# A change to a kernel

A Trainium2 kernel in raw Bass. Each change is traced through the code before it is run; then its result is given, and at the end why.

## The inputs

From the reference program:

~~~python
kernel_name = 'mk_gps_d1_gnn_r8_d19ee9'
~~~

The reference program's inputs, by name, type and shape:

~~~text
x: float32 [2500, 256]
src: int32 [80000]
dst: int32 [80000]
edge_type_8: int32 [80000]
L0_gnn_basis: float32 [4, 256, 256]
L0_gnn_comp: float32 [8, 4]
L0_gnn_loop_weight: float32 [256, 256]
L0_gnn_bias_param: float32 [256]
L0_mix_Wq: float32 [256, 256]
L0_mix_Wkv: float32 [512, 256]
L0_mix_Wproj: float32 [256, 256]
L0_mix_bproj: float32 [256]
L0_ffn_ln1_w: float32 [256]
L0_ffn_ln2_w: float32 [256]
L0_ffn_wq: float32 [256, 256]
L0_ffn_wk: float32 [128, 256]
L0_ffn_wv: float32 [128, 256]
L0_ffn_wo: float32 [256, 256]
L0_ffn_router_w: float32 [8, 256]
L0_ffn_w1: float32 [8, 682, 256]
L0_ffn_w2: float32 [8, 256, 682]
L0_ffn_w3: float32 [8, 682, 256]
~~~

## The kernel

This version passes the check below. Parts that the changes do not touch are left out, as marked.

~~~python
import math
import concourse.bass as bass
import numpy as np
from concourse import mybir
from contextlib import ExitStack
F32, F32R, I32, U32 = mybir.dt.float32, mybir.dt.float32r, mybir.dt.int32, mybir.dt.uint32
ALU, ACT, AX = mybir.AluOpType, mybir.ActivationFunctionType, mybir.AxisListType
P = 128
NODES, C, EDGES = 2500, 256, 80000
K2 = C // P
TILES = math.ceil(NODES / P)
LAST = NODES - (TILES - 1) * P
# ... lines 13 to 24 left out
NE, HID = 8, 682
# ... lines 26 to 44 left out
class Memory:
# ... lines 46 to 51 left out
    def sem(self, name):
        return self.ctx.enter_context(self.nc.semaphore(f"{self.stage}_{name}"))
# ... lines 54 to 69 left out
def stage_projections(nc, t, keep):
    with ExitStack() as ctx:
# ... lines 72 to 91 left out
        const_loaded, pad_zero, x_loaded = m.sem("const_loaded"), m.sem("pad_zero"), m.sem("x_loaded")
        basis_loaded, dense_loaded = m.sem("basis_loaded"), m.sem("dense_loaded")
        stats_step, std_ready = m.sem("stats_step"), m.sem("std_ready")
        mix_step, rel_split, w_hi_ready, w_lo_ready = m.sem("mix_step"), m.sem("rel_split"), m.sem("w_hi_ready"), m.sem("w_lo_ready")
        ones_ready = m.sem("ones_ready")
        xn_ready, transposed, hi_ready, lo_ready = (m.sem(n) for n in ("xn_ready", "transposed", "hi_ready", "lo_ready"))
        chunk_done, h_by_act, h_by_dve = m.sem("chunk_done"), m.sem("h_by_act"), m.sem("h_by_dve")
        h_stored = [m.sem(f"h_stored{s}") for s in range(2)]
        relu_done, k_exp_ready, q_exp_ready = m.sem("relu_done"), m.sem("k_exp_ready"), m.sem("q_exp_ready")
        kv_ready, qb_ready, context_done, context_kept = (m.sem(n) for n in ("kv_ready", "qb_ready", "context_done", "context_kept"))
        block = ctx.enter_context(nc.Block())
        PAIRS = (TILES - 2) // 2
        CHUNKS = 6
# ... lines 105 to 127 left out
        def _(act):
# ... lines 129 to 135 left out
            nc.scalar.activation(w_hi[:, :, H_COLS:WIDE], dense[:, :, :], ACT.Copy).then_inc(w_hi_ready, 1)
            for r in range(RELS):
                act.wait_ge(mix_step, BASES * (r + 1))
                nc.scalar.activation(w_hi[:, :, r * C:(r + 1) * C], rel[:, r % 2, :, :], ACT.Copy).then_inc(w_hi_ready, 1)
            def hi(n, s):
                act.wait_ge(transposed, n + 1)
                nc.scalar.activation(x_hi[s][:, :, :], psum_t[s][:, 0:C].rearrange("p (k c) -> p k c", k=K2), ACT.Copy).then_inc(hi_ready, 1)
# ... lines 143 to 146 left out
            def tile(n, s, use):
                first = isinstance(n, int) and n == 0
                last = isinstance(n, int) and n == TILES - 1
                at = 2 * s
                for j, c in enumerate((0, 2)):
# ... lines 152 to 154 left out
                    nc.scalar.activation(h_out[:, s, c, :], banks[(at + c) % 4][:, :], ACT.Copy).then_inc(h_by_act, 1)
# ... lines 156 to 168 left out
        def _(pe):
# ... lines 170 to 182 left out
            def chunk(n, s, c):
                if not (isinstance(n, int) and n == 0 and c < 4):
                    if c in (0, 4):
                        pe.wait_ge(h_by_act, n * 2 + (c == 4))
                    elif c in (1, 5):
# ... lines 188 to 193 left out
            def tile(n, s, use):
                first = isinstance(n, int) and n == 0
                last = isinstance(n, int) and n == TILES - 1
# ... lines 197 to 220 left out
        def _(dve):
# ... lines 222 to 232 left out
            def normalise(n, s):
                nc.vector.tensor_scalar(xn[:, s, :], residual[:, bass.ds(n, 1), :].rearrange("p a c -> p (a c)"), mv[:, bass.ds(n, 1), 0],
                                        rstd[:, bass.ds(n, 1)], ALU.subtract, ALU.mult).then_inc(xn_ready, 1)
            def lo(n, s):
                dve.wait_ge(hi_ready, n + 1)
                nc.vector.tensor_tensor(x_lo[s][:, :, :], psum_t[s][:, 0:C].rearrange("p (k c) -> p k c", k=K2), x_hi[s][:, :, :].bitcast(F32),
                                        ALU.subtract).then_inc(lo_ready, 1)
            normalise(0, 0)
            dve.wait_ge(w_hi_ready, 1)
            nc.vector.tensor_tensor(w_lo[:, :, H_COLS:WIDE], dense[:, :, :], w_hi[:, :, H_COLS:WIDE].bitcast(F32), ALU.subtract).then_inc(w_lo_ready, 1)
            dve.wait_ge(basis_loaded, 16 * (BASES + 1))
            for r in range(RELS):
# ... lines 245 to 253 left out
                nc.vector.tensor_tensor(w_lo[:, :, r * C:(r + 1) * C], rel[:, r % 2, :, :], w_hi[:, :, r * C:(r + 1) * C].bitcast(F32),
                                        ALU.subtract).then_inc(w_lo_ready, 1)
            def tile(n, s, use):
                first = isinstance(n, int) and n == 0
                last = isinstance(n, int) and n == TILES - 1
# ... lines 259 to 292 left out
def stage_edges(nc, t, keep):
    with ExitStack() as ctx:
# ... lines 295 to 308 left out
        edges_loaded, targets_loaded, iota_made, prep, spread = (m.sem(n) for n in ("edges_loaded", "targets_loaded", "iota_made", "prep", "spread"))
        extremes_ready, worst_found, flag_ready, ready, numbers_stored = (m.sem(n) for n in ("extremes_ready", "worst_found", "flag_ready", "ready", "numbers_stored"))
        slot_filled, gathered, group_used = m.sem("slot_filled"), m.sem("gathered"), m.sem("group_used")
        gather_turns = m.sem("gather_turns")
        wide_ready, wide_used, wide_added = m.sem("wide_ready"), m.sem("wide_used"), m.sem("wide_added")
# ... lines 314 to 369 left out
        def _(dve):
# ... lines 371 to 378 left out
            nc.vector.tensor_tensor(in_window[:, :].rearrange("p (g e) -> p g e", e=GROUP), dst_f[:, :].rearrange("p (g e) -> p g e", e=GROUP),
                                    base_f[:, :].unsqueeze(2).to_broadcast([P, GROUPS, GROUP]), ALU.subtract).then_inc(prep, 1)
# ... lines 381 to 443 left out
def span_order():
    order = [("hot", LOOPED)]
# ... lines 446 to 464 left out
    before = None
    for m in range(SPAN_HEADS):
# ... lines 467 to 479 left out
        for i in range(steps):
# ... lines 481 to 487 left out
            elif m:
# ... lines 489 to 494 left out
def stage_spans(nc, t, keep):
    with ExitStack() as ctx:
# ... lines 497 to 504 left out
        gates_T = late_h[:, :, :].rearrange("p a c -> p (a c)")[0:NE, 0:BANK]
# ... lines 506 to 511 left out
        router = m.sb("router", [P, K2, NE])
        router_hi, router_lo = m.sb("router_hi", [P, K2, NE], F32R), m.sb("router_lo", [P, K2, NE], F32R)
        logits, top, probs_e, index_u = m.sb("logits", [P, SPAN, NE]), m.sb("top", [P, SPAN, NE]), m.sb("probs_e", [P, SPAN, NE]), m.sb("index_u", [P, SPAN, NE], U32)
        index, gates = logits, top
        hit = m.sb("hit", [P, 2, SPAN, NE])
# ... lines 517 to 545 left out
        slot_filled = [m.sem(f"slot_filled{s}") for s in range(RING)]
        gathered = [m.sem(f"gathered{s}") for s in range(RING)]
        gather_turns, hot_ready, summed, added = (m.sem(n) for n in ("gather_turns", "hot_ready", "summed", "added"))
        proj_loaded, v_weights_loaded, weights_loaded, wo_loaded = (
            m.sem(n) for n in ("proj_loaded", "v_weights_loaded", "weights_loaded", "wo_loaded"))
        rope_loaded = m.sem("rope_loaded")
        q_copied, q_turned, q_T_ready, attended, den_step, attn_ready, attn_turned, attn_T_ready, mixed, mix_added = (
            m.sem(n) for n in ("q_copied", "q_turned", "q_T_ready", "attended", "den_step", "attn_ready", "attn_turned", "attn_T_ready", "mixed", "mix_added"))
        ready, cleared, wv_hi_ready, wv_lo_ready = (m.sem(n) for n in ("ready", "cleared", "wv_hi_ready", "wv_lo_ready"))
        agg_turned, agg_added, norm_step, z_ready, squared, h_ready, h_turned, hi_ready, lo_ready, v_done, v_kept = (
            m.sem(n) for n in ("agg_turned", "agg_added", "norm_step", "z_ready", "squared", "h_ready", "h_turned", "hi_ready",
                               "lo_ready", "v_done", "v_kept"))
        late_squared, late_h_ready, late_turned, late_hi_ready, late_lo_ready = (
            m.sem(n) for n in ("late_squared", "late_h_ready", "late_turned", "late_hi_ready", "late_lo_ready"))
        late_stored, logits_done, peak_taken, exps_ready, gates_ready, gates_turned, gates_kept, gates_stored = (
            m.sem(n) for n in ("late_stored", "logits_done", "peak_taken", "exps_ready", "gates_ready", "gates_turned", "gates_kept", "gates_stored"))
        w_hi_ready, w_lo_ready, projected, rotated_ready, doubled, part_hi, part_lo = (
            m.sem(n) for n in ("w_hi_ready", "w_lo_ready", "projected", "rotated_ready", "doubled", "part_hi", "part_lo"))
        max_done, max_free, max_step, turned, maxima_ready = (m.sem(n) for n in ("max_done", "max_free", "max_step", "turned", "maxima_ready"))
        score_done, score_free, probs_free, y_ready, out_done, out_step, out_free = (
            m.sem(n) for n in ("score_done", "score_free", "probs_free", "y_ready", "out_done", "out_step", "out_free"))
# ... lines 567 to 616 left out
        def _(act):
# ... lines 618 to 626 left out
            nc.scalar.activation(mask[:, :], const[:, MASK:MASK + P], ACT.Copy)
            nc.scalar.activation(mask_T[:, :], const[:, MASK_T:MASK_T + P], ACT.Copy)
            nc.scalar.activation(ident_r[:, :], const[:, IDENT:IDENT + P], ACT.Copy).then_inc(ready, 1)
            act.wait_ge(v_weights_loaded, 64)
            nc.scalar.activation(router_hi[:, :, :], router[:, :, :], ACT.Copy)
            nc.scalar.activation(wv_hi[:, :, :], raw_w[:, 0, :, :], ACT.Copy).then_inc(wv_hi_ready, 1)
# ... lines 633 to 636 left out
            def mix(i, s):
                n = i * RING + s
                act.wait_ge(q_turned, n)
                nc.scalar.activation(q_row, row_of(q_all, n), ACT.Copy).then_inc(q_copied, 1)
                act.wait_ge(q_turned, n + 1)
                nc.scalar.activation(q_T, pq[:, 0:C].rearrange("p (k c) -> p k c", k=K2), ACT.Copy).then_inc(q_T_ready, 1)
                act.wait_ge(attn_turned, n + 1)
                nc.scalar.activation(attn_T, pq[:, C:2 * C].rearrange("p (k c) -> p k c", k=K2), ACT.Copy).then_inc(attn_T_ready, 1)
            def split_hi(number, place):
                if number >= 2:
                    act.wait_ge(projected, number - 1)
                nc.scalar.activation(w_hi[number % 2][:, :, :], raw_w[:, place, :, :], ACT.Copy).then_inc(w_hi_ready, 1)
            def parts(number, scale, outputs):
                act.wait_ge(doubled, number + 1)
                for out in outputs:
                    ins = nc.scalar.activation(out, p_b[0:out.shape[0], :], ACT.Copy, scale=scale)
# ... lines 653 to 660 left out
            def take_hi(out, weight, done, ready, j):
                for s in range(2):
                    act.wait_ge(done, j * 2 + s + 1)
                    for k in range(K2):
                        ins = nc.scalar.activation(out[:, k, s * C:(s + 1) * C].rearrange("p (t c) -> p t c", t=2),
                                                   p_max[s][:, :].rearrange("p (t k c) -> p t k c", t=2, k=K2)[:, :, k, :], ACT.Copy, scale=weight[:, k:k + 1])
                    ins.then_inc(ready, 1)
            def keep_values(j):
                act.wait_ge(v_done, j + 1)
                for kv in range(NKV):
                    ins = nc.scalar.activation(v[:, kv, j * SPAN:(j + 1) * SPAN, 0:HD],
                                               p_max[0][:, :].rearrange("p (t a c) -> p t a c", t=SPAN, a=NKV)[:, :, kv, :], ACT.Copy)
# ... lines 673 to 679 left out
            def take_maxima(m):
                act.wait_ge(turned, m + 1)
                nc.scalar.activation(q_max[m % NKV][HD:HD + 2, :], p_b[HD:HD + 2, :], ACT.Copy).then_inc(maxima_ready, 1)
            def keep_sum(m):
                act.wait_ge(probs_free, steps_before(m + 1) + 2)
                act.wait_ge(out_done, m * SPAN)
                nc.scalar.activation(y_T[:, :], p_y[0:HD + 1, :], ACT.Copy).then_inc(y_ready, 1)
# ... lines 687 to 703 left out
            def late_gates(j):
                act.wait_ge(gates_turned, j + 1)
                nc.scalar.activation(gates_T, p_max[1][0:NE, :], ACT.Copy).then_inc(gates_kept, 1)
                act.wait_ge(gates_kept, j + 1)
                act.dma_start(keep["gate_rows"][:, j * BANK:(j + 1) * BANK], gates_T).then_inc(gates_stored, 16)
            over_spans(act, mix, lambda i, s: None, {
                "rope": load_rope, "key_weights": lambda j, kv: split_hi(j * PROJECTIONS + kv, kv * (1 + PER_KV)),
# ... lines 711 to 713 left out
                "weights": lambda m: split_hi(number_of(m), place_of(m)),
# ... lines 715 to 720 left out
        def _(pe):
# ... lines 722 to 849 left out
            def late_logits(j):
                pe.wait_ge(late_lo_ready, j * 2 + 2)
                for n in range(SPAN):
                    tile = slice(n * P, (n + 1) * P)
                    ins = split_product(nc, p_max[0][:, n * NE:(n + 1) * NE], [late_hi[:, k, tile] for k in range(K2)], [late_lo[:, k, tile] for k in range(K2)],
                                        [router_hi[:, k, :] for k in range(K2)], [router_lo[:, k, :] for k in range(K2)], True, True)
                ins.then_inc(logits_done, 1)
            def late_gates(j):
                pe.wait_ge(gates_ready, j + 1)
                for n in range(SPAN):
                    ins = nc.tensor.transpose(p_max[1][0:NE, n * P:(n + 1) * P], gates[:, n, :], ident)
# ... lines 861 to 868 left out
        def _(dve):
# ... lines 870 to 879 left out
            nc.vector.tensor_tensor(router_lo[:, :, :], router[:, :, :], router_hi[:, :, :].bitcast(F32), ALU.subtract)
            nc.vector.tensor_tensor(wv_lo[:, :, :], raw_w[:, 0, :, :], wv_hi[:, :, :].bitcast(F32), ALU.subtract).then_inc(wv_lo_ready, 1)
# ... lines 882 to 913 left out
            def split_lo(number, place):
                dve.wait_ge(w_hi_ready, number + 1)
                nc.vector.tensor_tensor(w_lo[number % 2][:, :, :], raw_w[:, place, :, :], w_hi[number % 2][:, :, :].bitcast(F32), ALU.subtract).then_inc(w_lo_ready, 1)
# ... lines 917 to 946 left out
            def normal(j):
                then(nc.vector.tensor_scalar(value[:, 0, :], mv[:, :, 1], EPS_LN, None, ALU.add))
                root(0)
                for n in range(SPAN):
                    tile = SPAN * j + n
                    nc.vector.tensor_scalar(z[:, tile, :], residual[:, tile, :], mv[:, n, 0:1], inv[:, 0, n:n + 1], ALU.subtract, ALU.mult).then_inc(z_ready, 1)
# ... lines 953 to 963 left out
            def take_lo(out, hi, weight, done, ready, j):
                for s in range(2):
                    dve.wait_ge(done, j * 2 + s + 1)
                    cols = slice(s * C, (s + 1) * C)
                    for k in range(K2):
                        ins = nc.vector.scalar_tensor_tensor(out[:, k, cols].rearrange("p (t c) -> p t c", t=2),
                                                             p_max[s][:, :].rearrange("p (t k c) -> p t k c", t=2, k=K2)[:, :, k, :], weight[:, k:k + 1],
                                                             hi[:, k, cols].bitcast(F32).rearrange("p (t c) -> p t c", t=2), ALU.mult, ALU.subtract)
# ... lines 972 to 975 left out
            def key_low(j, kv):
                dve.wait_ge(part_hi, j * PROJECTIONS + kv + 1)
                x = slice(j * BANK, (j + 1) * BANK)
                nc.vector.tensor_tensor(k_lo[kv][0:HD, x], p_b[0:HD, :], k_hi[kv][0:HD, x].bitcast(F32), ALU.subtract).then_inc(part_lo, 1)
            def query_low(m):
                dve.wait_ge(part_hi, number_of(m) + 1)
                q = q_both[m % NKV]
                nc.vector.scalar_tensor_tensor(q[HD:P, :], p_b[HD:P, :], HD ** -0.5, q[HD:P, :].bitcast(F32), ALU.mult, ALU.subtract).then_inc(part_lo, 1)
# ... lines 984 to 989 left out
            def combine_maxima(m):
                done = m * COMBINE
                dve.wait_ge(max_free, steps_before(m + 1) + 2)
                nc.vector.tensor_reduce(neg_max[:, :], neg[:, m % NKV, :, 0:m // NH + 1], AX.X, ALU.min).then_inc(max_step, 1)
                dve.wait_ge(max_step, done + 1)
                nc.vector.tensor_copy(neg_hi[:, :], neg_max[:, :]).then_inc(max_step, 1)
                dve.wait_ge(max_step, done + 2)
                dve.wait_ge(turned, m)
                nc.vector.tensor_copy(columns[:, :, HD], neg_hi[:, :].bitcast(F32)).then_inc(max_step, 1)
                nc.vector.tensor_tensor(columns[:, :, HD + 1], neg_max[:, :], neg_hi[:, :].bitcast(F32), ALU.subtract).then_inc(max_step, 1)
            def add_output(m, half):
                for n in range(2 * half, 2 * half + 2):
                    done = m * SPAN + (n + 1)
                    one = inverse[:, n % 2:n % 2 + 1]
                    dve.wait_ge(out_done, done)
                    nc.vector.reciprocal(one, outs[n % 2][:, C:C + 1]).then_inc(out_step, 1)
                    dve.wait_ge(out_step, done)
                    row = z[:, SPAN * (m // NH) + n, :]
                    nc.vector.scalar_tensor_tensor(row, outs[n % 2][:, 0:C], one, row, ALU.mult, ALU.add).then_inc(out_free, 1)
            def late_value(j):
                dve.wait_ge(late_squared, SPAN * (j + 1))
                then(nc.vector.tensor_scalar(value[:, 2, :], mean_sq[:, 1, :], 1.0 / C, EPS_RMS, ALU.mult, ALU.add))
                dve.wait_ge(out_free, SPAN * NH * (j + 1) + 2)
                span = slice(SPAN * j, SPAN * (j + 1))
                nc.vector.tensor_tensor(residual[:, span, :], residual[:, span, :], z[:, span, :], ALU.add)
            def late_rows(j):
                root(2)
                scaled_rows(j, 2, late_h, late_h_ready)
            def spread(rows):
                return rows.unsqueeze(2).to_broadcast([P, SPAN, NE])
            def late_peak(j):
                dve.wait_ge(logits_done, j + 1)
                logit = p_max[0][:, 0:SPAN * NE].rearrange("p (t e) -> p t e", e=NE)
                then(nc.vector.tensor_reduce(peak[:, :], logit, AX.X, ALU.max))
                nc.vector.tensor_tensor(logits[:, :, :], logit, spread(peak[:, :]), ALU.subtract).then_inc(peak_taken, 1)
            def late_pick(j):
                dve.wait_ge(exps_ready, j + 1)
                then(nc.vector.tensor_reduce(total[:, :], probs_e[:, :, :], AX.X, ALU.add))
                then(nc.vector.reciprocal(scale[:, :], total[:, :]))
                then(nc.vector.tensor_tensor(probs_e[:, :, :], probs_e[:, :, :], spread(scale[:, :]), ALU.mult))
                for n in range(SPAN):
                    ins = nc.vector.max(top[:, n, :], probs_e[:, n, :])
                then(ins)
                for n in range(SPAN):
                    ins = nc.vector.max_index(index_u[:, n, :], top[:, n, :], probs_e[:, n, :])
                then(ins)
                nc.vector.tensor_copy(index[:, :, :], index_u[:, :, :])
                then(nc.vector.tensor_tensor(total[:, :], top[:, :, 0], top[:, :, 1], ALU.add))
                then(nc.vector.tensor_scalar(total[:, :], total[:, :], 1e-9, None, ALU.add))
                then(nc.vector.reciprocal(scale[:, :], total[:, :]))
                then(nc.vector.tensor_tensor(pair[:, :, :], top[:, :, 0:2], scale[:, :].unsqueeze(2).to_broadcast([P, SPAN, 2]), ALU.mult))
                for one in range(2):
                    ins = nc.vector.tensor_tensor(hit[:, one, :, :], spread(index[:, :, one]), window_iota[:, 0:NE].unsqueeze(1).to_broadcast([P, SPAN, NE]), ALU.is_equal)
                then(ins)
                for one in range(2):
                    ins = nc.vector.tensor_tensor(hit[:, one, :, :], hit[:, one, :, :], spread(pair[:, :, one]), ALU.mult)
                then(ins)
                nc.vector.tensor_tensor(gates[:, :, :], hit[:, 0, :, :], hit[:, 1, :, :], ALU.add).then_inc(gates_ready, 1)
            over_spans(dve, mix, sum_, {
                "hot": lambda g: make_hot(g // RING, g % RING), "sum": lambda g: add_sum(g // RING, g % RING),
                "key_weights": lambda j, kv: split_lo(j * PROJECTIONS + kv, kv * (1 + PER_KV)), "sums": add_sums, "normal": normal,
                "value_2": second_value, "h": h_rows, "h_lo": lambda j: take_lo(h_lo, h_hi, norm_w, hi_ready, lo_ready, j),
                "key_project": key_project, "key_double": key_low,
                "weights": lambda m: split_lo(number_of(m), place_of(m)), "project": lambda m: rotate(number_of(m)),
                "double": query_low, "maxima": maxima, "combine": combine_maxima, "out": add_output,
                "late_value": late_value, "late_rows": late_rows, "late_lo": lambda j: take_lo(late_lo, late_hi, norm2_w, late_hi_ready, late_lo_ready, j),
                "late_logits": late_peak, "late_pick": late_pick})
CHUNKS = HID // P
REST = HID - CHUNKS * P
REST_SHARE = P // REST
REST_GROUPS = math.ceil(NE / REST_SHARE)
TOKENS = 500
ROUNDS = NODES // TOKENS
GROUP_STEPS = ROUNDS * CHUNKS
def stage_experts(nc, t, keep):
    with ExitStack() as ctx:
        m = Memory(nc, ctx, "experts")
        h_hi, h_lo, acc_T = keep["h_hi"], keep["h_lo"], keep["acc_T"]
        raw_up, raw_down = m.sb("raw_up", [P, 2, K2, CHUNKS * P]), m.sb("raw_down", [P, CHUNKS, C])
        up_hi, up_lo = ([m.sb(f"up_{x}{s}", [P, 2, K2, CHUNKS * P], F32R) for s in range(2)] for x in ("hi", "lo"))
        down_hi, down_lo = ([m.sb(f"down_{x}{s}", [P, CHUNKS, C], F32R) for s in range(2)] for x in ("hi", "lo"))
        gate = m.sb("gate", [P, 2, NODES])
        hidden = m.sb("hidden", [P, 3, TOKENS])
# ... lines 1073 to 1078 stand in the diff
        one_done, three_done, silu_done, multiplied, gated, hi_done, lo_done, down_done, round_done, acc_added = (
            m.sem(n) for n in ("one_done", "three_done", "silu_done", "multiplied", "gated", "hi_done", "lo_done", "down_done", "round_done", "acc_added"))
        block = ctx.enter_context(nc.Block())
        TAIL = REST_GROUPS * ROUNDS
        MAIN = NE * GROUP_STEPS
        def over_groups(eng, group, tail):
            group(0, 0, 0)
            with eng.Fori(0, (NE - 2) // 2) as i:
                group(i * 2 + 1, 1, i)
                group(i * 2 + 2, 0, i + 1)
            group(NE - 1, 1, NE // 2 - 1)
            tail()
        def over_rounds(eng, g, round_):
            round_(g, g * GROUP_STEPS, 0, 0)
            with eng.Fori(1, ROUNDS) as r:
                round_(g, g * GROUP_STEPS + r * CHUNKS, r * TOKENS, r)
        def steps_of_tail():
            for n in range(TAIL):
                yield n, MAIN + n, n % CHUNKS, (n // ROUNDS) % 2, n % ROUNDS * TOKENS
# ... lines 1098 to 1105 stand in the diff
                if isinstance(g, int) and g == 0:
                    load_tokens(TOKENS, NODES, tokens_loaded[1])
                if not (isinstance(g, int) and g <= 1):
                    sp.wait_ge(gated, (g - 1) * GROUP_STEPS)
                sp.dma_start(gate[:, s, :], keep["gate_rows"][bass.ds(g, 1), 0:NODES].rearrange("a n -> (a n)").partition_broadcast(P)).then_inc(gates_loaded[s], 16)
# ... lines 1111 to 1117 stand in the diff
                    sp.wait_ge(gated, (NE - 1) * GROUP_STEPS if j == 0 else MAIN + (j - 1) * ROUNDS)
                    for e in range(REST_SHARE):
                        top = P if e == REST_SHARE - 1 else (e + 1) * REST
                        expert = min(j * REST_SHARE + e, NE - 1)
                        sp.dma_start(gate[e * REST:top, s, :], keep["gate_rows"][expert, 0:NODES].partition_broadcast(top - e * REST)).then_inc(gates_loaded[s], 16)
            def load_tokens(start, end, loaded):
                for tensor, name in ((h_hi, "tokens_hi"), (h_lo, "tokens_lo")):
                    sp.dma_start(tensor[:, :, start:end].bitcast(F32), keep[name][:, :, start:end]).then_inc(loaded, 16)
            load_tokens(0, TOKENS, tokens_loaded[0])
            over_groups(sp, load, tail)
# ... lines 1128 to 1133 stand in the diff
                pool.sem_inc(split_turns, 1)
# ... lines 1135 to 1141 stand in the diff
                                        ALU.subtract).then_inc(weights_ready, 1)
            def tail():
                for j in range(REST_GROUPS):
                    split(NE + j, j % 2, 1)
# ... lines 1146 to 1151 stand in the diff
                    act.wait_ge(lo_done, n - 1)
                nc.scalar.activation(hidden[:, q % 3, :], psum_1[q % 3][:, 0:TOKENS], ACT.Silu).then_inc(silu_done, 1)
            def hi(n, q):
                act.wait_ge(gated, n + 1)
                if not (isinstance(n, int) and n < CHUNKS):
                    act.wait_ge(down_done, n - (CHUNKS - 1))
                nc.scalar.activation(hid_hi[:, q, :], hidden[:, q % 3, :], ACT.Copy).then_inc(hi_done, 1)
            def step(n, q):
                silu(n, q)
                if not (isinstance(n, int) and n == 0):
                    hi(n - 1, (q - 1) % CHUNKS)
            def tail():
                for _, n, q, _, _ in steps_of_tail():
                    step(n, q)
                hi(MAIN + TAIL - 1, CHUNKS - 1)
            def group(g, s, uses):
                over_rounds(act, g, lambda g, n, col, r: [step(n + c, c) for c in range(CHUNKS)])
            over_groups(act, group, tail)
        @block.tensor
        def _(pe):
            def up(n, q, s, c, col):
                if not (isinstance(n, int) and n < 2):
                    pe.wait_ge(multiplied, n - 1)
                cols, x = slice(c * P, (c + 1) * P), bass.ds(col, TOKENS)
                for w, (bank, done) in enumerate(((psum_1, one_done), (psum_3, three_done))):
                    split_product(nc, bank[q % 3][:, 0:TOKENS], [up_hi[s][:, w, k, cols] for k in range(K2)], [up_lo[s][:, w, k, cols] for k in range(K2)],
                                  [h_hi[:, k, x] for k in range(K2)], [h_lo[:, k, x] for k in range(K2)], True, True).then_inc(done, 1)
            def down(n, q, s, c, first, last, rounds):
                pe.wait_ge(lo_done, n + 1)
                if first and not (isinstance(rounds, int) and rounds == 0):
                    pe.wait_ge(acc_added, rounds)
                for k in range(K2):
                    rows = slice(k * P, (k + 1) * P)
                    ins = split_product(nc, psum_o[k][:, 0:TOKENS], [down_hi[s][:, c, rows]], [down_lo[s][:, c, rows]],
                                        [hid_hi[:, q, :]], [hid_lo[:, q, :]], first, last)
                ins.then_inc(down_done, 1)
                if last:
# ... lines 1189 to 1195 stand in the diff
                    for c in range(CHUNKS):
                        up(n + c, c, s, c, col)
                        if c >= 2:
                            down(n + (c - 2), c - 2, s, c - 2, c == 2, False, g * ROUNDS + r)
                        elif not (isinstance(n, int) and n == 0):
                            before = (1 - s) if isinstance(r, int) else s
                            down(n + (c - 2), CHUNKS - 2 + c, before, CHUNKS - 2 + c, False, c == 1, None)
                over_rounds(pe, g, round_)
            def tail():
                def tail_down(n):
                    if n < 0:
                        down(MAIN + n, CHUNKS + n, 1, CHUNKS + n, False, n == -1, None)
                    else:
# ... lines 1209 to 1215 stand in the diff
                tail_down(TAIL - 1)
            over_groups(pe, group, tail)
        @block.vector
        def _(dve):
            def add(rounds, col):
                dve.wait_ge(round_done, rounds + 1)
                for k in range(K2):
                    place = acc_T[:, k, bass.ds(col, TOKENS)]
                    ins = nc.vector.tensor_tensor(place, place, psum_o[k][:, 0:TOKENS], ALU.add)
                ins.then_inc(acc_added, 1)
            def lo(n, q):
                dve.wait_ge(hi_done, n + 1)
                nc.vector.tensor_tensor(hid_lo[:, q, :], hidden[:, q % 3, :], hid_hi[:, q, :].bitcast(F32), ALU.subtract).then_inc(lo_done, 1)
            def step(n, q, s, col):
                here = hidden[:, q % 3, :]
                dve.wait_ge(silu_done, n + 1)
                dve.wait_ge(three_done, n + 1)
                nc.vector.tensor_tensor(here, here, psum_3[q % 3][:, 0:TOKENS], ALU.mult).then_inc(multiplied, 1)
                dve.wait_ge(multiplied, n + 1)
                nc.vector.tensor_tensor(here, here, gate[:, s, bass.ds(col, TOKENS)], ALU.mult).then_inc(gated, 1)
                if not (isinstance(n, int) and n == 0):
                    lo(n - 1, (q - 1) % CHUNKS)
            def group(g, s, uses):
                dve.wait_ge(gates_loaded[s], uses * 16 + 16)
                def round_(g, n, col, r):
                    for c in range(CHUNKS):
                        if c == 2 and not (isinstance(n, int) and n == 0):
                            if isinstance(r, int):
                                add(g * ROUNDS - 1, NODES - TOKENS)
                            else:
                                add(g * ROUNDS + r - 1, col - TOKENS)
                        step(n + c, c, s, col)
                over_rounds(dve, g, round_)
            def tail():
                for i, n, q, s, col in steps_of_tail():
                    if i % ROUNDS == 0:
                        dve.wait_ge(gates_loaded[s], 16 * (NE // 2) + 16 * REST_SHARE * (i // ROUNDS // 2 + 1))
                    if i == 2:
                        add(NE * ROUNDS - 1, NODES - TOKENS)
                    if i >= 3:
                        add(NE * ROUNDS + i - 3, (i - 3) % ROUNDS * TOKENS)
                    step(n, q, s, col)
# ... lines 1258 to 1263 stand in the diff
def stage_output(nc, t, keep, out):
    with ExitStack() as ctx:
        m = Memory(nc, ctx, "output")
        residual, const, acc_T = keep["residual"], keep["const"], keep["acc_T"]
        part = [m.sb(f"part{s}", [P, K2, P]) for s in range(2)]
        rows = m.sb("rows", [P, 2, C])
        psum = [m.ps(f"turned{s}") for s in range(2)]
        part_ready, turned, rows_ready = m.sem("part_ready"), m.sem("turned"), m.sem("rows_ready")
        stored = [m.sem(f"stored{s}") for s in range(2)]
        block = ctx.enter_context(nc.Block())
        PAIRS = TILES // 2 - 1
        def over(eng, tile):
            tile(0, 0, 0, P)
            tile(1, 1, 0, P)
            with eng.Fori(1, PAIRS) as i:
                tile(i * 2, 0, i, P)
                tile(i * 2 + 1, 1, i, P)
            tile(TILES - 2, 0, PAIRS, P)
            tile(TILES - 1, 1, PAIRS, LAST)
        def opens(n):
            return isinstance(n, int) and n < 2
        @block.scalar
        def _(act):
            def tile(n, s, use, tall):
                if not opens(n):
                    act.wait_ge(turned, n - 1)
                nc.scalar.activation(part[s][:, :, 0:tall], acc_T[:, :, bass.ds(n * P, tall)], ACT.Copy).then_inc(part_ready, 1)
            over(act, tile)
        @block.tensor
        def _(pe):
            def tile(n, s, use, tall):
                pe.wait_ge(part_ready, n + 1)
                if not opens(n):
                    pe.wait_ge(rows_ready, n - 1)
                for k in range(K2):
                    ins = nc.tensor.transpose(psum[s][0:tall, k * P:(k + 1) * P], part[s][:, k, 0:tall], const[:, IDENT:IDENT + P])
                ins.then_inc(turned, 1)
            over(pe, tile)
        @block.vector
        def _(dve):
            def tile(n, s, use, tall):
                dve.wait_ge(turned, n + 1)
                if not opens(n):
                    dve.wait_ge(stored[s], use * 16)
                nc.vector.tensor_tensor(rows[0:tall, s, :], residual[0:tall, bass.ds(n, 1), :].rearrange("p a c -> p (a c)"), psum[s][0:tall, 0:C],
                                        ALU.add).then_inc(rows_ready, 1)
            over(dve, tile)
        @block.sync
        def _(sp):
            def tile(n, s, use, tall):
                sp.wait_ge(rows_ready, n + 1)
                sp.dma_start(out[bass.ds(n * P, tall), :], rows[0:tall, s, :]).then_inc(stored[s], 16)
            over(sp, tile)
            for s in range(2):
                sp.wait_ge(stored[s], 16 * (TILES // 2))
def program(nc, t, out):
    with ExitStack() as ctx:
        m = Memory(nc, ctx, "kept")
        keep = {"residual": m.sb("residual", [P, TILES, C]), "const": m.sb("const", [P, CONSTANTS]),
                "q_all": m.sb("q_all", [P, TILES, C]),
                "h_rows": nc.dram_tensor("h_rows", (PADDED, H_COLS), F32, kind="Internal").ap(),
                "tokens_hi": nc.dram_tensor("tokens_hi", (P, K2, PADDED), F32, kind="Internal").ap(),
                "tokens_lo": nc.dram_tensor("tokens_lo", (P, K2, PADDED), F32, kind="Internal").ap(),
                "row_numbers": nc.dram_tensor("row_numbers", (P, COLUMNS), I32, kind="Internal").ap(),
                "gate_rows": nc.dram_tensor("gate_rows", (NE, PADDED), F32, kind="Internal").ap()}
        keep["h_table"] = keep["h_rows"].rearrange("n (r c) -> (n r) c", r=RELS)
        keep["z"] = keep["q_all"]
        with ExitStack() as nodes:
            m = Memory(nc, nodes, "nodes")
            keep.update(context=m.sb("context", [P, K2, P + 4]))
            stage_projections(nc, t, keep)
            keep.update(agg_T=m.sb("agg_T", [P, K2, PADDED + WINDOW]), in_window=m.sb("in_window", [P, COLUMNS]),
                        base=m.sb("base", [P, GROUPS], I32), window_iota=m.sb("window_iota", [P, WINDOW]),
                        rows=m.sb("rows", [P, RING, GROUP, C]), slots=[m.sb(f"slot{s}", [P, GROUP], I32) for s in range(RING)])
            stage_edges(nc, t, keep)
            stage_spans(nc, t, keep)
        with ExitStack() as inner:
            m = Memory(nc, inner, "tokens")
            keep.update(h_hi=m.sb("h_hi", [P, K2, NODES], F32R), h_lo=m.sb("h_lo", [P, K2, NODES], F32R))
            keep["acc_T"] = keep["z"][:, :, :].rearrange("p t c -> p (t c)")[:, 0:K2 * NODES].rearrange("p (k n) -> p k n", k=K2)
            stage_experts(nc, t, keep)
            stage_output(nc, t, keep, out)
def attention_arrays(a):
# ... lines 1347 to 1351 left out
    up = np.stack([w1, w3], axis=1)
    whole = CHUNKS * P
    rest_up = np.zeros((REST_GROUPS, 2, C, P), up.dtype)
    rest_down = np.zeros((REST_GROUPS, P, C), w2.dtype)
    for e in range(NE):
# ... lines 1357 to 1394 left out
    return run(nc, [arrays], core_ids=[0]).results[0]["out"]
~~~

## The check

Each version is built for the chip and then run in the instruction-level simulator with its race detector on. The run must end, and the outputs must be finite and agree with the reference within bounds. A version can fail by a data race, a semaphore race, a deadlock, NaN or inf, wrong values, a read of memory that it has not written, or a refusal by the build. The simulator fills memory that was never written with NaN and refuses most reads of bytes that still belong to an earlier tile. The race detector takes semaphore waits and drains, with what follows from them, as order. Queue order serves between TensorE's matmuls and transposes, except in the row-tile case below; on another engine it does not order a compute instruction's write after an earlier compute instruction's read, whatever the distance. It also counts as data races, when nothing orders them, two engines on one PSUM bank and 32-partition quadrant, reads included; two matmuls from different row tiles of one tiling mode into one bank and quadrant; and two Pool instructions in which different Q7 cores both read or both write the same 16 partitions, the cores being counted from each operand's start partition. A wait on an engine's compute instruction covers its earlier compute instructions. Most reads of SBUF or PSUM bytes last written under another tensor's name are refused, padding included.

## Change 1, to the kernel above

~~~diff
--- before.py
+++ after.py
@@ -1073,6 +1073,7 @@
         hid_hi, hid_lo = m.sb("hid_hi", [P, CHUNKS, TOKENS], F32R), m.sb("hid_lo", [P, CHUNKS, TOKENS], F32R)
         psum_1, psum_3 = [m.ps(f"one{s}") for s in range(3)], [m.ps(f"three{s}") for s in range(3)]
         psum_o = [m.ps(f"out{k}") for k in range(K2)]
+        first_hi_ready, first_ready = m.sem("first_hi_ready"), m.sem("first_ready")
         tokens_loaded = [m.sem(f"tokens_loaded{s}") for s in range(2)]
         raw_loaded, split_turns, split_hi, weights_ready, acc_zero = (m.sem(n) for n in ("raw_loaded", "split_turns", "split_hi", "weights_ready", "acc_zero"))
         gates_loaded = [m.sem(f"gates_loaded{s}") for s in range(2)]
@@ -1098,8 +1099,10 @@
         @block.sync
         def _(sp):
             def load(g, s, uses):
-                if not (isinstance(g, int) and g == 0):
-                    sp.wait_ge(weights_ready, g)
+                if isinstance(g, int) and g == 1:
+                    sp.wait_ge(first_ready, 2)
+                elif not (isinstance(g, int) and g == 0):
+                    sp.wait_ge(weights_ready, g - 1)
                 for w in range(2):
                     sp.dma_start(raw_up[:, w, :, :], t["up_T"][bass.ds(g, 1), w].rearrange("g (k p) n -> p (g k) n", p=P)).then_inc(raw_loaded, 16)
                 sp.dma_start(raw_down[:, :, :], t["down_T"][bass.ds(g, 1)].rearrange("g (k p) n -> p (g k) n", p=P)).then_inc(raw_loaded, 16)
@@ -1111,7 +1114,7 @@
             def tail():
                 for j in range(REST_GROUPS):
                     g, s = NE + j, j % 2
-                    sp.wait_ge(weights_ready, g)
+                    sp.wait_ge(weights_ready, g - 1)
                     for w in range(2):
                         sp.dma_start(raw_up[:, w, :, 0:P], t["rest_up_T"][j, w].rearrange("(k p) n -> p k n", p=P)).then_inc(raw_loaded, 16)
                     sp.dma_start(raw_down[:, 0, :], t["rest_down_T"][j]).then_inc(raw_loaded, 16)
@@ -1128,6 +1131,8 @@
         @block.gpsimd
         def _(pool):
             def split(g, s, chunks):
+                if isinstance(g, int) and g == 0:
+                    return
                 pool.wait_ge(raw_loaded, g * 48 + 48)
                 if not (isinstance(g, int) and g <= 1):
                     pool.wait_ge(down_done, (g - 1) * GROUP_STEPS if not isinstance(g, int) or g <= NE else MAIN + (g - NE - 1) * ROUNDS)
@@ -1135,7 +1140,7 @@
                 cols = slice(0, chunks * P)
                 nc.gpsimd.tensor_copy(up_hi[s][:, :, :, cols], raw_up[:, :, :, cols])
                 nc.gpsimd.tensor_copy(down_hi[s][:, 0:chunks, :], raw_down[:, 0:chunks, :]).then_inc(split_hi, 1)
-                pool.wait_ge(split_hi, g + 1)
+                pool.wait_ge(split_hi, g)
                 for w in range(2):
                     nc.gpsimd.tensor_tensor(up_lo[s][:, w, :, cols], raw_up[:, w, :, cols], up_hi[s][:, w, :, cols].bitcast(F32), ALU.subtract)
                 nc.gpsimd.tensor_tensor(down_lo[s][:, 0:chunks, :], raw_down[:, 0:chunks, :], down_hi[s][:, 0:chunks, :].bitcast(F32),
@@ -1146,6 +1151,9 @@
             over_groups(pool, lambda g, s, uses: split(g, s, CHUNKS), tail)
         @block.scalar
         def _(act):
+            act.wait_ge(raw_loaded, 48)
+            nc.scalar.activation(up_hi[0][:, :, :, :], raw_up[:, :, :, :], ACT.Copy).then_inc(first_hi_ready, 1)
+            nc.scalar.activation(down_hi[0][:, :, :], raw_down[:, :, :], ACT.Copy).then_inc(first_hi_ready, 1)
             def silu(n, q):
                 act.wait_ge(one_done, n + 1)
                 if not (isinstance(n, int) and n < 2):
@@ -1189,7 +1197,10 @@
                     pe.wait_ge(down_done, n + 1)
                     pe.sem_inc(round_done, 1)
             def group(g, s, uses):
-                pe.wait_ge(weights_ready, g + 1)
+                if isinstance(g, int) and g == 0:
+                    pe.wait_ge(first_ready, 2)
+                else:
+                    pe.wait_ge(weights_ready, g)
                 def round_(g, n, col, r):
                     if isinstance(g, int) and g == 0:
                         pe.wait_ge(tokens_loaded[0 if isinstance(r, int) else 1], 32)
@@ -1209,7 +1220,7 @@
                         down(MAIN + n, n % CHUNKS, (n // ROUNDS) % 2, 0, True, True, NE * ROUNDS + n)
                 for i, n, q, s, col in steps_of_tail():
                     if i % ROUNDS == 0:
-                        pe.wait_ge(weights_ready, NE + i // ROUNDS + 1)
+                        pe.wait_ge(weights_ready, NE + i // ROUNDS)
                     up(n, q, s, 0, col)
                     tail_down(i - 2)
                 tail_down(TAIL - 2)
@@ -1258,6 +1269,10 @@
                 lo(MAIN + TAIL - 1, CHUNKS - 1)
                 for i in range(TAIL - 3, TAIL):
                     add(NE * ROUNDS + i, i % ROUNDS * TOKENS)
+            dve.wait_ge(first_hi_ready, 1)
+            nc.vector.tensor_tensor(up_lo[0][:, :, :, :], raw_up[:, :, :, :], up_hi[0][:, :, :, :].bitcast(F32), ALU.subtract).then_inc(first_ready, 1)
+            dve.wait_ge(first_hi_ready, 2)
+            nc.vector.tensor_tensor(down_lo[0][:, :, :], raw_down[:, :, :], down_hi[0][:, :, :].bitcast(F32), ALU.subtract).then_inc(first_ready, 1)
             nc.vector.memset(acc_T[:, :, :], 0.0).then_inc(acc_zero, 1)
             dve.wait_ge(acc_zero, 1)
             over_groups(dve, group, tail)
~~~

### Trace

1. Inventory of the diff.
   - Hunk 1 adds semaphores `first_hi_ready` and `first_ready`.
   - Hunk 2 alters the wait in sync's `load` before the DMAs into `raw_up` and `raw_down`: `first_ready` at 2 for an int `g == 1`, else `weights_ready` at `g - 1`.
   - Hunk 3 lowers the tail's wait on `weights_ready` from `g` to `g - 1`.
   - Hunk 4 makes Pool's `split` return for int `g == 0`.
   - Hunk 5 lowers Pool's own wait on `split_hi` from `g + 1` to `g`.
   - Hunk 6 gives ScalarE two copies, `raw_up` to `up_hi[0]` and `raw_down` to `down_hi[0]`.
   - Hunk 7 makes TensorE's group 0 wait on `first_ready` 2 and the others on `weights_ready` at `g`.
   - Hunk 8 lowers TensorE's tail wait by one.
   - Hunk 9 gives VectorE two subtractions into `up_lo[0]` and `down_lo[0]`.

2. Numbers. `HID` 682 gives `CHUNKS = 682 // 128 = 5`. `ROUNDS = 2500 // 500 = 5`, `GROUP_STEPS = 25`, `NE = 8`. REST is 42, REST_SHARE 3, REST_GROUPS 3. `over_groups` runs `group(0, 0, 0)`, then `with eng.Fori(0, (NE - 2) // 2) as i:` with three trips of `group(i * 2 + 1, 1, i)` and `group(i * 2 + 2, 0, i + 1)`, then `group(NE - 1, ...)`, then the tail. Groups 1 to 6 therefore carry a `g` built from the loop variable. Only 0, 7 and the tail's 8, 9 and 10 are Python ints.

3. New count of `weights_ready`. Pool now increments it for splits 1, 2, ..., 10, so after split g it stands at g. TensorE's group g waits for g, as required; at the tail `NE + i // ROUNDS` is 8, 9, 10, which are splits 8, 9 and 10. `load(g)` for g of 2 or more needs split g-1 finished, value g-1, which is what the new line asks. The tail's j = 0 needs split 7 and asks for 7. These counts agree.

4. Pool's own waits. Split 1 is the first to increment `split_hi`, to 1, and `pool.wait_ge(split_hi, g)` asks for 1. `raw_loaded` for g = 1 is `1 * 48 + 48 = 96`, which counts the 48 of load 0 as well; nothing about that was altered. `split_turns` is incremented once less, and no printed line waits on it, so the shift has no reader in this stage.

5. Operands of the first split. ScalarE copies SBUF fp32 into F32R tiles over a `[P, 2, 2, 640]` pattern. VectorE subtracts `up_hi[0]` read as F32 from `raw_up`, both at partition 0. Pool used the same tensors in the same shapes; ScalarE and VectorE may both read and write SBUF. VectorE waits `first_hi_ready` 1 then 2, incremented by the copies in their order, so both hi tiles are whole before they are read.

6. Readers of slot 0. TensorE's group 0 waits `first_ready` 2, which covers both VectorE subtractions and, behind their waits, both ScalarE copies. Pool's split 2 rewrites slot 0 after `down_done` reaches `(2 - 1) * 25 = 25`; TensorE issued that only after `first_ready` 2. Question: could Pool overwrite `up_hi[0]` while VectorE still reads it? The chain through `pe.wait_ge(first_ready, 2)` rules that out.

7. Is load 1 held until group 0's raw weights have been read? The intended guard is
   `if isinstance(g, int) and g == 1:` / `sp.wait_ge(first_ready, 2)`.
   Group 1 reaches `load` as `i * 2 + 1` with i the `Fori` variable at 0. That is not a Python int: a device loop is traced once for all trips, and the file leans on exactly this elsewhere, as in `tokens_loaded[0 if isinstance(r, int) else 1]`, where rounds 1 to 4 of a `Fori` take index 1. No call passes the int 1, so the branch is never emitted.

8. What is emitted for the first trip is the `elif`: `isinstance(g, int) and g == 0` is false, so `sp.wait_ge(weights_ready, g - 1)` with the value 0. A semaphore at 0 meets this at once. For the second trip g = 3 and the wait is 2, and for the odd trip after it g = 5 and 4; those hold. Only g = 1 lost its guard. Before the change the same trip asked for `weights_ready` at 1, meaning Pool had finished split 0.

9. Does anything else on sync hold load 1? In `load(0)` sync issues two DMAs into `raw_up`, one into `raw_down`, then `load_tokens(TOKENS, NODES, ...)` and the gate row, all without waits. The wait `sp.wait_ge(gated, (g - 1) * GROUP_STEPS)` stands after the raw DMAs in `load(1)` and is 0 besides. Issuing a DMA does not await its completion. The Trainium skill's page "DMA: Bandwidth & Descriptors" states that two DMAs through the same engine or queue are not ordered in their writes, and that only the full completion count orders them.

10. Consequence. Load 1's `raw_up` DMAs write the same bytes as load 0's, with no wait between, so write races write. They also race with ScalarE's read `activation(up_hi[0]..., raw_up...)` and VectorE's read in `tensor_tensor(up_lo[0]..., raw_up...)`, since neither reader's completion is awaited by sync. `raw_down` is in the same position. No schedule adds an order.

11. Could a semaphore race be met earlier? `act.wait_ge(raw_loaded, 48)` can now be met by increments of load 1 along with those of load 0, since six DMAs may be in flight on one counter. That is a genuine second fault, but each of load 1's increments comes with or after its write into `raw_up`, which already conflicts. Mixed weights would also give wrong values, later. No wait lacks an increment, so no deadlock follows: Pool's 96 is reached and the rest proceeds.

12. Remaining places. VectorE's new instructions precede the `memset` of `acc_T`, a different tensor. ScalarE's copies precede its first `silu`, and `one_done` is produced only after `first_ready` 2; TensorE's wait depends on VectorE and ScalarE prologues that depend only on load 0, so there is no cycle. No tile was added, so space is unchanged.

13. Weighing. The guard for group 1 is dead because group 1 is a loop trip, and the live wait there is for zero. The unordered DMA writes into `raw_up` and `raw_down` are present on every schedule and come before the shared-counter fault on `raw_loaded` and before any wrong output. The forecast is a data race in the experts stage.

Verdict before the run: it fails with a data race (chance of passing: 3 in 100).

### Result

The version failed with a data race.

~~~text
RaceCondition: Single-core race (core 0)
WRITE(experts_raw_up) without proper synchronization with prior op WRITE(experts_raw_up) that updates experts_raw_loaded to 16, but this WRITE only waited on experts_raw_loaded >= 0. Both are SDMA packets (numbered per (queue, engine) ring, over the whole run, in the order their producers registered them): prior is packets on HWDGE queue of SP (qSPDynamicHW) engines 0,1,2,3,4,5,6,7,8,9,10,11,12,13,14,15 (#154 on engine 0); current is packets on HWDGE queue of SP (qSPDynamicHW) engines 0,1,2,3,4,5,6,7,8,9,10,11,12,13,14,15 (#160 on engine 0): same ring (engine 0), but no packet from #154 up to  [cut]
Prior Instruction I-11234 :  SP DMACopy out=[dt.float32@experts_raw_up_set:[[2560, 128], [640, 2], [1, 640]]] in=[dt.float32@up_T_set:[[640, 128], [81920, 2], [1, 640]]] queue=qSPDynamicHW mode=Copy oob_is_err=True cce_op=AluOpType.bypass single_packet=False ant_dge_precooked=True  update:S[experts_raw_loaded]+=16
Current Instruction I-11254 :  SP DMACopy out=[dt.float32@experts_raw_up_set:[[2560, 128], [640, 2], [1, 640]], R64[SP_bcreg0_lo:SP_bcreg0_hi]] in=[dt.float32@up_T_set:R[SP_tmp_11252][[640, 128], [81920, 2], [1, 640]], R64[SP_bcreg0_lo:SP_bcreg0_hi]] queue=qSPDynamicHW mode=Copy oob_is_err=True cce_op=AluOpType.bypass single_packet=False ant_dge_precooked=True  update:S[experts_raw_loaded]+=16
~~~

## Trying a fix

Steps 7 to 10 found this fault: I-11254 is load 1's first `raw_up` write, unordered after load 0's I-11234, with `raw_loaded` waited only to 0; the ring text is cut. A repair can make loop-traced loads wait for `first_ready` 2 too.

~~~diff
--- before.py
+++ after.py
@@ -1100,7 +1100,6 @@
         def _(sp):
             def load(g, s, uses):
-                if isinstance(g, int) and g == 1:
+                if not (isinstance(g, int) and g == 0):
                     sp.wait_ge(first_ready, 2)
-                elif not (isinstance(g, int) and g == 0):
                     sp.wait_ge(weights_ready, g - 1)
                 for w in range(2):
~~~

Load 1 now waits for both VectorE subtractions, which follow both ScalarE copies and the wait for `raw_loaded` 48. That orders its writes after load 0's writes and reads, and its increments after the counted ones. Later trips meet the extra wait at once. The first split depends only on load 0, so no cycle arises. The remaining risk is a fault in the new copies that the early stop hid. Chance of passing: 91 in 100.

The patched version passed the check.

The run confirms that the guard in `load` was the fault and that the change's counts hold in the simulator; the patched version was not run on a chip. The patch cures the fault. Load 1 has to wait for the first split in any case, because `raw_up` and `raw_down` have one copy each, so no part of the change and no needed overlap is given up. From group 2 on the added wait repeats an order already held.

## Why change 1 failed

The deciding rule is on the Trainium skill's page "DMA: Bandwidth & Descriptors": two DMAs on one queue are not ordered in their writes, so the later one must wait for the earlier one's completion, directly or through work that waited for it. By it a chip could mix two groups' weights (not run).

In the kernel before the change, `weights_ready` at `g`, here 1, protected these lines through Pool's split of group 0.

The trace in hindsight. The forecast was right. Step 7 decided it, and step 8 gave the wait for 0; the message confirms the write against write of step 10. Step 5 is false in "Pool used the same tensors in the same shapes": Pool made `up_lo` in two instructions, `for w in range(2)`, each [128, 2, 640], while VectorE takes [128, 2, 2, 640] in one. The patched version keeps that instruction, which settles its legality for the check. In step 11, the third of load 1's increments belongs to the write into `raw_down`, which conflicts in the same way. The second fault, in step 11, is `raw_loaded` 48 met by increments of both loads; the patched version lacks it, because load 1 waits for `first_ready` 2, behind ScalarE's wait for that 48. The result also settles that load 1's missing guard is met before any wrong value.

To carry over. When a change special-cases one iteration with a test such as `isinstance(g, int) and g == 1`, check that this iteration is issued with a Python int and not from inside a `Fori`, and evaluate the wait that is emitted instead for that trip.
